# A change to a kernel

A Trainium2 kernel in Tile for eight cores. Each change is traced through the code before it is run; then its result is given, and at the end why.

## The inputs

From the reference program:

~~~python
kernel_name = 'mk_seq_postln_d1_jaxref_r8_237d5a'
~~~

The reference program's inputs, by name, type and shape, before any split over the cores:

~~~text
L0_attn_x: bfloat16 [2, 1024, 512]
L0_attn_wq: bfloat16 [512, 512]
L0_attn_wk: bfloat16 [512, 512]
L0_attn_wv: bfloat16 [512, 512]
L0_attn_wo: bfloat16 [512, 512]
L0_ffn_ln_w: bfloat16 [512]
L0_ffn_gate_w: bfloat16 [1792, 512]
L0_ffn_up_w: bfloat16 [1792, 512]
L0_ffn_down_w: bfloat16 [512, 1792]
~~~

## The kernel

This version passes the check below.

~~~python
from contextlib import ExitStack
import numpy as np
import concourse.bass as bass
from concourse import mybir
BF = mybir.dt.bfloat16
F32 = mybir.dt.float32
I32 = mybir.dt.int32
AF = mybir.ActivationFunctionType
ALU = mybir.AluOpType
AX = mybir.AxisListType
GROUPS = [list(range(8))]
PSUM = bass.MemoryType.PSUM
EPS = 1e-5
NEG = -1e30
SHIFT = 64.0
FLOOR = 72.0
BOUND = 1.05
ROUNDS = ((0, 2), (1, 3))
NW = 256 + 3 * 896
CHUNKS = (0, 2, 1, 3)
def input_shard_spec():
    hg = ("core_a", "core_b")
    return {
        "L0_attn_wq": (hg, None),
        "L0_attn_wk": (hg, None),
        "L0_attn_wv": (hg, None),
        "L0_attn_wo": (hg, "hbm"),
        "L0_ffn_ln_w": (hg,),
        "L0_ffn_gate_w": ("hbm", hg),
        "L0_ffn_up_w": ("hbm", hg),
        "L0_ffn_down_w": (hg, "hbm"),
    }
def _tables():
    t = np.arange(1024, dtype=np.float64)
    rows = np.stack([np.cos(t), np.sin(t), -np.sin(t)])
    return np.ascontiguousarray(rows.reshape(3, 8, 128).transpose(2, 0, 1).reshape(128, 24)).astype(np.float32)
class Step:
    def __init__(self, name, eng, dur, deps, fn, acq, rel, lat):
        self.name, self.eng, self.dur, self.deps, self.fn, self.acq, self.rel, self.lat = name, eng, dur, deps, fn, acq, rel, lat
class Plan:
    SYNC = 0.14
    def __init__(self, slots):
        self.slots = dict(slots)
        self.steps = {}
        self.uses = {}
        self.soft = []
        self.bonus = {}
    def add(self, name, eng, dur, deps=(), fn=None, acq=(), rel=(), lat=0.0):
        assert name not in self.steps, name
        eng = eng if isinstance(eng, dict) else {eng: dur}
        for d in deps:
            assert d in self.steps, (name, d)
        self.steps[name] = Step(name, eng, min(eng.values()), tuple(deps), fn, tuple(acq), tuple(rel), lat)
        for k in rel:
            self.uses[k] = self.uses.get(k, 0) + 1
    def order(self):
        steps = list(self.steps.values())
        rank = {}
        users = {s.name: [] for s in steps}
        for s in steps:
            for d in s.deps:
                users[d].append(s.name)
        for a, b in self.soft:
            users[a].append(b)
        left = {s.name: len(users[s.name]) for s in steps}
        before = {s.name: list(s.deps) for s in steps}
        for a, b in self.soft:
            before[b].append(a)
        ready = [s.name for s in steps if not left[s.name]]
        topo = []
        while ready:
            n = ready.pop()
            topo.append(self.steps[n])
            for d in before[n]:
                left[d] -= 1
                if not left[d]:
                    ready.append(d)
        assert len(topo) == len(steps)
        for s in topo:
            rank[s.name] = s.dur + s.lat + self.SYNC + max([rank[u] for u in users[s.name]], default=0.0)
        for n, b in self.bonus.items():
            rank[n] += b
        free_at = {e: 0.0 for s in steps for e in s.eng}
        done, where, tag_of, out = {}, {}, {}, []
        free = dict(self.slots)
        uses = dict(self.uses)
        releases = []
        pending = sorted(steps, key=lambda s: -rank[s.name])
        now = 0.0
        while pending:
            for t, k in [r for r in releases if r[0] <= now]:
                releases.remove((t, k))
                uses[k] -= 1
                if uses[k] == 0:
                    free[tag_of[k]] += 1
            moved = False
            for s in pending:
                engs = [e for e in s.eng if free_at[e] <= now]
                if not engs or any(d not in done for d in s.deps):
                    continue
                e = min(engs, key=lambda e: s.eng[e])
                if any(done[d] + (0.0 if where[d] == e else self.SYNC) > now + 1e-9 for d in s.deps):
                    continue
                need = {}
                for tag, _ in s.acq:
                    need[tag] = need.get(tag, 0) + 1
                if any(free[t] < n for t, n in need.items()):
                    continue
                for tag, k in s.acq:
                    free[tag] -= 1
                    tag_of[k] = tag
                end = now + s.eng[e]
                free_at[e] = end
                done[s.name], where[s.name] = end + s.lat, e
                releases += [(end + self.SYNC, k) for k in s.rel]
                out.append((now, s, e))
                pending.remove(s)
                moved = True
                break
            if not moved:
                nxt = [t for t in free_at.values() if t > now] + [t for t, _ in releases if t > now]
                nxt += [t + d for t in done.values() for d in (0.0, self.SYNC) if t + d > now + 1e-9]
                assert nxt, ("stuck", [s.name for s in pending][:20])
                now = min(nxt)
        return out
def kernel(tc, ins, outs):
    nc = tc.nc
    x = ins["L0_attn_x"]
    wq, wk, wv, wo = (ins["L0_attn_w" + s] for s in "qkvo")
    lnw, gw, uw, dw = (ins["L0_ffn_" + s] for s in ("ln_w", "gate_w", "up_w", "down_w"))
    out = outs[0]
    tab_d = nc.inline_tensor(_tables(), name="rope_tab")
    with ExitStack() as st:
        cst = st.enter_context(tc.tile_pool(name="cst", bufs=1))
        wk_pool = st.enter_context(tc.tile_pool(name="work", bufs=2))
        pp = st.enter_context(tc.tile_pool(name="probs", bufs=6))
        ps_sc = st.enter_context(tc.tile_pool(name="ps_sc", bufs=2, space=PSUM))
        ps_pv = st.enter_context(tc.tile_pool(name="ps_pv", bufs=1, space=PSUM))
        ps_mm = st.enter_context(tc.tile_pool(name="ps_mm", bufs=3, space=PSUM))
        warm = cst.tile([1, 2], F32, name="warm")
        nc.vector.memset(warm[:], 0.0)
        zer = cst.tile([128, 272], BF, name="zer")
        nc.vector.memset(zer[:], 0.0)
        nc.scalar.activation(warm[:, 0:1], warm[:, 1:2], AF.Exp)
        pid = nc.sync.partition_id()
        bat = pid % 2
        xt_in = [cst.tile([128, 2, 512], BF, name=f"xin{c}") for c in range(4)]
        wqkv_n = cst.tile([128, 3, 512], BF, name="wqkv_n")
        for i, w in enumerate((wq, wk, wv)):
            nc.scalar.dma_start(out=wqkv_n[:, i, :], in_=w[:, :])
        tab = cst.tile([128, 3, 8], F32, name="tab")
        for c in range(4):
            nc.sync.dma_start(
                out=xt_in[c][:],
                in_=x[bass.ds(bat, 1), c * 256:(c + 1) * 256, :].rearrange("o (j p) f -> p (o j) f", p=128),
            )
            if c == 0:
                nc.scalar.dma_start(out=tab[:], in_=tab_d[:, :].rearrange("p (a b) -> p a b", a=3))
        lnw1 = cst.tile([128, 1], BF, name="lnw1")
        nc.sync.dma_start(out=lnw1[:], in_=lnw[:].rearrange("(p o) -> p o", o=1))
        wo_n = cst.tile([128, 256], BF, name="wo_n")
        nc.sync.dma_start(out=wo_n[:], in_=wo[:, :])
        gu_n = cst.tile([128, 2, 7, 128], BF, name="gu_n")
        nc.sync.dma_start(out=gu_n[:, 0], in_=gw[:, :].rearrange("(n p) c -> p n c", p=128))
        nc.sync.dma_start(out=gu_n[:, 1], in_=uw[:, :].rearrange("(n p) c -> p n c", p=128))
        d_n = cst.tile([128, 896], BF, name="d_n")
        nc.sync.dma_start(out=d_n[:], in_=dw[:, :])
        xres = []
        for r, chs in enumerate(ROUNDS):
            n = len(chs)
            t = cst.tile([64 * n, 512], BF, name=f"xres{r}")
            for b in range(2):
                for i, c in enumerate(chs):
                    o = (b * n + i) * 32
                    nc.sync.dma_start(out=t[o:o + 32, :], in_=x[b, bass.ds(pid * 32 + c * 256, 32), :])
            xres.append(t)
        ident = cst.tile([128, 128], BF, name="ident")
        nc.gpsimd.memset(ident[:], 1.0)
        nc.gpsimd.affine_select(ident[:], ident[:], pattern=[[1, 128]], compare_op=ALU.is_equal, fill=0.0, base=0, channel_multiplier=-1)
        aug = [cst.tile([128, 2, 2, 8, 32], BF, name=f"aug{i}") for i in range(4)]
        KT = cst.tile([128, 2, 4, 1024], BF, name="KT")
        nc.vector.memset(KT[:].rearrange("p a b c -> p (a b c)"), 0.0)
        V = cst.tile([128, 8, 8, 17], BF, name="V")
        def zero_aug(i):
            nc.gpsimd.memset(aug[i][:].rearrange("p a b h d -> p (a b h d)").bitcast(F32), 0.0)
            nc.gpsimd.memset(aug[i][:, :, 1, :, 16:17], 1.0)
        zero_aug(0)
        nc.gpsimd.memset(V[:, :, :, 16:17], 1.0)
        for i in range(1, 4):
            zero_aug(i)
        mskT = cst.tile([128, 2, 128], BF, name="mskT")
        nc.gpsimd.memset(mskT[:], 0.0)
        nc.gpsimd.affine_select(mskT[:], mskT[:], pattern=[[0, 2], [1, 128]], compare_op=ALU.is_ge, fill=NEG, base=0, channel_multiplier=-1)
        mskS = cst.tile([128, 2, 128], BF, name="mskS")
        nc.gpsimd.memset(mskS[:], 0.0)
        nc.gpsimd.affine_select(mskS[:], mskS[:], pattern=[[0, 2], [-1, 128]], compare_op=ALU.is_ge, fill=NEG, base=0, channel_multiplier=1)
        identf = cst.tile([128, 128], F32, name="identf")
        nc.gpsimd.tensor_copy(identf[:], ident[:])
        onesf = cst.tile([8, 128], F32, name="onesf")
        nc.gpsimd.memset(onesf[:], 1.0)
        wT = cst.tile([128, 4, 384], BF, name="wT")
        n2 = cst.tile([128, 8, 16], F32, name="n2")
        QTs = [cst.tile([128, 2, 256], BF, name=f"QT{c}") for c in range(4)]
        QAs = [cst.tile([128, 2, 256], BF, name=f"QA{c}") for c in range(2)]
        flag = cst.tile([1, 1], I32, name="flag")
        wsh = cst.tile([128, NW], BF, name="wsh")
        WT = cst.tile([128, 8, NW], BF, name="WT")
        lw = cst.tile([128, 1], F32, name="lw")
        T = {}
        plan = Plan({"mm": 3, "sc": 2, "pv": 1, "P": 6, "xT": 3, "sq": 4, "A": 3})
        add = plan.add
        def copy(e, o, i):
            (nc.scalar.copy if e == "ACT" else nc.vector.tensor_copy)(o, i)
        def ps_tile(tag, shape, dt, name):
            return {"mm": ps_mm, "sc": ps_sc, "pv": ps_pv}[tag].tile(shape, dt, tag=tag, name=name)
        for nm, t in (("w", 2.6), ("x0", 3.4), ("x1", 4.2), ("x2", 5.0), ("x3", 7.3), ("wo", 5.6), ("g", 6.8), ("u", 8.6), ("d", 9.3)):
            add("ld_" + nm, "DMA_" + nm, t)
        def f(e):
            T["w"] = ps = ps_tile("sc", [128, 4, 4, 128], BF, "ps_w")
            for i in range(3):
                for k in range(4):
                    nc.tensor.transpose(ps[:, i, k, :], wqkv_n[:, i, k * 128:(k + 1) * 128], ident[:])
        add("W", "PE", 1.3, ["ld_w"], f, acq=[("sc", "w")])
        for r in range(2):
            def f(e, r=r):
                copy(e, wT[:, :, r * 128:(r + 1) * 128].rearrange("p k (i m) -> p i k m", i=2),
                     T["w"][:, 0:2].rearrange("p i k (m r) -> p i k m r", r=2)[:, :, :, :, r])
            add(f"We{r}", {"ACT": 0.48, "DVE": 0.6}, 0, ["W"], f, rel=["w"])
        add("We2", {"ACT": 0.48, "DVE": 0.6}, 0, ["W"], lambda e: copy(e, wT[:, :, 256:384], T["w"][:, 2]), rel=["w"])
        for c in range(4):
            def f(e, c=c):
                T["x", c] = ps = ps_tile("mm", [128, 4, 256], BF, f"ps_x{c}")
                for k in range(4):
                    for j in range(2):
                        nc.tensor.transpose(ps[:, k, j * 128:(j + 1) * 128], xt_in[c][:, j, k * 128:(k + 1) * 128], ident[:])
                T["xT", c] = wk_pool.tile([128, 4, 256], BF, tag="xT", bufs=3, name=f"xT{c}")
            add(f"xT{c}", "PE", 0.8 if c == 0 else 0.48, [f"ld_x{c}"], f, acq=[("mm", f"x{c}"), ("xT", f"xT{c}")])
            for h in range(2):
                add(f"xE{c}{h}", {"ACT": 0.48, "DVE": 0.33}, 0, [f"xT{c}"],
                    lambda e, c=c, h=h: copy(e, T["xT", c][:, 2 * h:2 * h + 2], T["x", c][:, 2 * h:2 * h + 2]), rel=[f"x{c}"])
            tag = "sc" if c == 0 else "mm"
            for j in range(2):
                blk = 2 * c + j
                def f(e, c=c, j=j, blk=blk, tag=tag):
                    T["q", blk] = pq = ps_tile(tag, [128, 512], F32, f"ps_q{blk}")
                    for k in range(4):
                        nc.tensor.matmul(pq[:, 0:384], T["xT", c][:, k, j * 128:(j + 1) * 128], wT[:, k, :], start=(k == 0), stop=(k == 3))
                add(f"Q{blk}", "PE", 0.8, ["We0", "We1", "We2", f"xE{c}0", f"xE{c}1"], f, acq=[(tag, f"q{blk}")], rel=[f"xT{c}"])
                def f(e, blk=blk):
                    T["A", blk] = wk_pool.tile([128, 256], F32, tag="rotA", bufs=3, name=f"rotA{blk}")
                    nc.scalar.activation(T["A", blk][:], T["q", blk][:, 0:256], AF.Copy, scale=tab[:, 0, blk:blk + 1])
                add(f"A{blk}", "ACT", 0.36, [f"Q{blk}"], f, acq=[("A", f"A{blk}")])
                def f(e, c=c, j=j, blk=blk):
                    pq, A = T["q", blk], T["A", blk]
                    agv = aug[c][:, j].rearrange("p s h d -> p (s h) d")
                    nc.vector.scalar_tensor_tensor(
                        agv[:, :, 0:8], pq[:, 128:256].rearrange("p (m i) -> p m i", i=8), tab[:, 2, blk:blk + 1],
                        A[:, 0:128].rearrange("p (m i) -> p m i", i=8), op0=ALU.mult, op1=ALU.add)
                    nc.vector.scalar_tensor_tensor(
                        agv[:, :, 8:16], pq[:, 0:128].rearrange("p (m i) -> p m i", i=8), tab[:, 1, blk:blk + 1],
                        A[:, 128:256].rearrange("p (m i) -> p m i", i=8), op0=ALU.mult, op1=ALU.add)
                add(f"R{blk}", "DVE", 0.53, [f"A{blk}"], f, rel=[f"q{blk}", f"A{blk}"])
                add(f"V{blk}", {"ACT": 0.16, "DVE": 0.2}, 0, [f"Q{blk}"],
                    lambda e, blk=blk: copy(e, V[:, blk, :, 0:16], T["q", blk][:, 256:384].rearrange("p (h d) -> p h d", h=8)), rel=[f"q{blk}"])
                lo = 0 if c > 1 else 8
                def f(e, c=c, j=j, blk=blk, lo=lo):
                    agv = aug[c][:, j].rearrange("p s h d -> p (s h) d")
                    T["sq", blk] = sq = wk_pool.tile([128, 16, 16], F32, tag="sq", bufs=4, name=f"sq{blk}")
                    nc.gpsimd.tensor_mul(sq[:, lo:, :], agv[:, lo:, 0:16], agv[:, lo:, 0:16])
                add(f"S{blk}", "POOL", 0.4 if lo else 0.65, [f"R{blk}"], f, acq=[("sq", f"sq{blk}")])
                add(f"N{blk}", "DVE", 0.2 if lo else 0.34, [f"S{blk}"],
                    lambda e, blk=blk, lo=lo: nc.vector.tensor_reduce(n2[:, blk, lo:], T["sq", blk][:, lo:, :], axis=AX.X, op=ALU.add),
                    rel=[f"sq{blk}"])
            def f(e, c=c):
                T["k", c] = ps = ps_tile("mm", [128, 2, 256], BF, f"ps_kT{c}")
                for j in range(2):
                    for g in range(2):
                        nc.tensor.transpose(
                            ps[:, g, j * 128:(j + 1) * 128],
                            aug[c][:, j, 1, 4 * g:4 * g + 4, :].rearrange("p h d -> p (h d)"), ident[:])
            add(f"K{c}", "PE", 0.28, [f"R{2 * c}", f"R{2 * c + 1}"], f, acq=[("mm", f"k{c}")])
            for h in range(4):
                add(f"Ke{c}_{h}", {"ACT": 0.48, "DVE": 0.33}, 0, [f"K{c}"],
                    lambda e, c=c, h=h: copy(e, KT[32 * h:32 * h + 32, :, h, c * 256:(c + 1) * 256], T["k", c][32 * h:32 * h + 32]), rel=[f"k{c}"])
        def q_transpose(c, nm):
            ps = ps_tile("mm", [128, 2, 256], BF, f"ps_q{nm}{c}")
            for j in range(2):
                for g in range(2):
                    nc.tensor.transpose(
                        ps[:, g, j * 128:(j + 1) * 128],
                        aug[c][:, j, 0, 4 * g:4 * g + 4, :].rearrange("p h d -> p (h d)"), ident[:])
            return ps
        def add_q(c, nm, dst, deps):
            def f(e):
                T["q" + nm, c] = q_transpose(c, nm)
            add(f"Q{nm}{c}", "PE", 0.28, deps, f, acq=[("mm", f"q{nm}{c}")])
            add(f"Q{nm}e{c}", {"ACT": 0.48, "DVE": 0.33}, 0, [f"Q{nm}{c}"], lambda e: copy(e, dst[:], T["q" + nm, c][:]), rel=[f"q{nm}{c}"])
        def head_mm(o, lhsT, rhs, start):
            nc.tensor.matmul(o, lhsT, rhs, start=start, stop=True, skip_group_check=True)
        def k_ready(c):
            return [f"Ke{c}_{h}" for h in range(4)]
        def rowmax_units(c, j):
            nblk = 2 * c + j + 1
            for k0 in range(0, nblk, 4):
                W = 128 * min(4, nblk - k0)
                for gs in ([(0, 1)] if W <= 256 else [(0,), (1,)]):
                    for p in range(2):
                        yield k0, W, 128 * k0 + W == 128 * nblk, gs, p
        def rowmax_mm(sc, QT, j, k0, W, diag, gs, p):
            n = len(gs)
            v = sc[:, :, 0:n * W].rearrange("p e (g w) -> p e g w", g=n)
            if diag:
                for e in range(2):
                    nc.tensor.matmul(v[:, e, :, W - 128:W], ident[:], mskS[:, 0:n, :], start=True, stop=True, skip_group_check=True)
            for i, g in enumerate(gs):
                for e in range(2):
                    head_mm(v[:, e, i, :], QT[:, g, j * 128:(j + 1) * 128], KT[:, g, 2 * p + e, k0 * 128:k0 * 128 + W], not diag)
            return v
        def rowmax_reduce(mx, v, gs, p):
            nc.vector.tensor_reduce(
                mx[:, gs[0]:gs[0] + len(gs), 2 * p:2 * p + 2].rearrange("p g e -> p e g"), v, axis=AX.X, op=ALU.max)
        def lower(c, j, mx):
            nc.vector.tensor_tensor(
                aug[c][:, j, 0, :, 16], aug[c][:, j, 0, :, 16], mx.rearrange("p g h -> p (g h)"), op=ALU.subtract)
        for c in range(2):
            add_q(c, "a", QAs[c], [f"R{2 * c}", f"R{2 * c + 1}"])
            for j in range(2):
                mx = cst.tile([128, 2, 4], F32, name=f"mx{c}{j}")
                names = []
                for u, unit in enumerate(rowmax_units(c, j)):
                    nm = f"m{c}{j}{u}"
                    def f(e, c=c, j=j, unit=unit, nm=nm):
                        T[nm] = rowmax_mm(ps_tile("sc", [128, 2, 512], F32, nm), QAs[c], j, *unit)
                    cols = len(unit[3]) * unit[1] * 2
                    add("M" + nm, "PE", 0.13 * (1 + unit[2]) + cols / 1950 - 0.1, [f"Qae{c}"] + [n for i in range(c + 1) for n in k_ready(i)], f, acq=[("sc", nm)])
                    add("X" + nm, "DVE", 0.07 + cols / 960, ["M" + nm],
                        lambda e, nm=nm, mx=mx, unit=unit: rowmax_reduce(mx, T[nm], *unit[3:]), rel=[nm])
                    names.append("X" + nm)
                add(f"L{c}{j}", "DVE", 0.08, names, lambda e, c=c, j=j, mx=mx: lower(c, j, mx))
            add_q(c, "b", QTs[c], [f"L{c}0", f"L{c}1"])
        def small(name, shape, dt=F32):
            return cst.tile(shape, dt, name=name)
        kh, km, kd, nq, sd = small("kh", [128, 8]), small("km", [8, 1]), small("kd", [8, 8]), small("nq", [128, 4, 8]), small("sd", [128, 4, 8], I32)
        smx, mn, m1 = small("smx", [128, 2, 2, 8]), small("mn", [128, 1]), small("m1", [1, 1])
        add("B0", "DVE", 0.14, [f"N{b}" for b in range(8)],
            lambda e: nc.vector.tensor_reduce(kh[:], n2[:, :, 8:16].rearrange("p b h -> p h b"), axis=AX.X, op=ALU.max))
        def f(e):
            T["pk"] = ps_tile("mm", [8, 128], F32, "ps_k")
            nc.tensor.transpose(T["pk"][:], kh[:], identf[:])
        add("B1", "PE", 0.2, ["B0"], f, acq=[("mm", "pk")])
        def f(e):
            nc.vector.reduce_max(km[:], T["pk"][:], axis=AX.X)
            nc.vector.tensor_scalar(kd[:], identf[0:8, 0:8], km[:], None, op0=ALU.mult)
        add("B2", "DVE", 0.45, ["B1"], f, rel=["pk"])
        def f(e):
            T["pb"] = ps_tile("mm", [128, 8], F32, "ps_kb")
            nc.tensor.matmul(T["pb"][:], onesf[:], kd[:], start=True, stop=True)
        add("B3", "PE", 0.15, ["B2"], f, acq=[("mm", "pb")])
        def f(e):
            nc.vector.tensor_tensor(nq[:], n2[:, 4:8, 0:8], T["pb"][:].unsqueeze(1).to_broadcast([128, 4, 8]), op=ALU.mult)
            nc.vector.tensor_scalar(sd[:], nq[:].bitcast(I32), 0.5, float(0x1FBD1DF5), op0=ALU.mult, op1=ALU.add)
            for c in (2, 3):
                nc.vector.tensor_scalar(
                    aug[c][:, :, 0, :, 16], sd[:, 2 * c - 4:2 * c - 2, :].bitcast(F32), -BOUND, 4.0 * SHIFT, op0=ALU.mult, op1=ALU.add)
        add("B4", "DVE", 0.6, ["B3"], f, rel=["pb"])
        for c in (2, 3):
            add_q(c, "b", QTs[c], ["B4"])
        for p in range(2):
            def f(e, p=p):
                T["ps", p] = ps = ps_tile("sc", [128, 2, 512], F32, f"ps_s{p}")
                for o in range(8):
                    QT, j, g = QTs[2 + o // 4], o // 2 % 2, o % 2
                    for i in range(2):
                        head_mm(ps[:, i, o * 32:o * 32 + 32], QT[:, g, j * 128:(j + 1) * 128], KT[:, g, 2 * p + i, 0:32], True)
            add(f"B5{p}", "PE", 0.42, ["Qbe2", "Qbe3"] + k_ready(0), f, acq=[("sc", f"ps{p}")])
            add(f"B6{p}", "DVE", 0.6, [f"B5{p}"],
                lambda e, p=p: nc.vector.tensor_reduce(
                    smx[:, p], T["ps", p][:, :, 0:256].rearrange("p e (a k) -> p e a k", k=32), axis=AX.X, op=ALU.max),
                rel=[f"ps{p}"])
        add("B7", "DVE", 0.1, ["B60", "B61"],
            lambda e: nc.vector.tensor_reduce(mn[:], smx[:].rearrange("p a e b -> p (a e b)"), axis=AX.X, op=ALU.min))
        def f(e):
            T["pm"] = ps_tile("mm", [1, 128], F32, "ps_m")
            nc.tensor.transpose(T["pm"][:], mn[:], identf[:])
        add("B8", "PE", 0.15, ["B7"], f, acq=[("mm", "pm")])
        def f(e):
            nc.vector.tensor_reduce(m1[:], T["pm"][:], axis=AX.X, op=ALU.min)
            nc.vector.tensor_scalar(flag[:], m1[:], -4.0 * FLOOR, None, op0=ALU.is_lt)
        add("B9", "DVE", 0.4, ["B8"], f, rel=["pm"])
        ENG = mybir.EngineType
        def f(e):
            need = nc.values_load(flag[:], engines=[ENG.PE, ENG.DVE], min_val=0, max_val=1)
            with tc.If(need > 0):
                sc = ps_tile("sc", [128, 2, 512], F32, "sc_if")
                mxs = cst_if.tile([128, 2, 2, 4], F32, name="mx_if")
                for c in (2, 3):
                    for j in range(2):
                        for unit in rowmax_units(c, j):
                            rowmax_reduce(mxs[:, min(unit[0], 1)], rowmax_mm(sc, QTs[c], j, *unit), *unit[3:])
                        nc.vector.tensor_max(mxs[:, 0], mxs[:, 0], mxs[:, 1])
                        lower(c, j, mxs[:, 0])
                    nc.vector.tensor_copy(QTs[c][:], q_transpose(c, "f")[:])
        cst_if = cst
        add("IFv", "DVE", 1.5, ["B9"], None, acq=[("sc", "if"), ("mm", "if2")])
        add("IF", "PE", 1.7, ["B9"], f, rel=["if", "if2"])
        add("IFe", "DVE", 0.3, ["IF", "IFv"], None)
        def woT(k):
            return WT[:, :, 0:256].rearrange("p (n h) (a c) -> p h a n c", h=2, a=2)[:, k // 2, k % 2]
        def guT(s, k, i):
            o = 256 + s * 896 + (i % 7) * 128
            return WT[:, 2 * k + i // 7, o:o + 128]
        def dT(i):
            o = 2048 + (i % 7) * 128
            return WT[:].rearrange("p (n h) f -> p h n f", h=2)[:, i // 7, :, o:o + 128]
        add("lw", "POOL", 0.1, ["ld_wo"], lambda e: nc.gpsimd.tensor_copy(lw[:], lnw1[:]))
        def add_w(nm, n, src, o, scale, dep):
            def f(e):
                T["w" + nm] = ps = ps_tile("mm", [128, n * 128], BF, "ps_w" + nm)
                for i in range(n):
                    nc.tensor.transpose(ps[:, i * 128:(i + 1) * 128], src(i), ident[:])
            add("w" + nm, "PE", 0.07 * n, [dep], f, acq=[("mm", "w" + nm)])
            def f(e):
                if e == "ACT":
                    nc.scalar.activation(wsh[:, o:o + n * 128], T["w" + nm][:], AF.Copy, scale=scale)
                else:
                    nc.vector.tensor_scalar(wsh[:, o:o + n * 128], T["w" + nm][:], scale, None, op0=ALU.mult)
            add("we" + nm, {"ACT": 0.06 + n * 0.108, "DVE": 0.06 + n * 0.08}, 0, ["w" + nm, "lw"], f, rel=["w" + nm])
        add_w("o", 2, lambda i: wo_n[:, i * 128:(i + 1) * 128], 0, 1.0, "ld_wo")
        add_w("g", 7, lambda i: gu_n[:, 0, i, :], 256, lw[:], "ld_g")
        add_w("u", 7, lambda i: gu_n[:, 1, i, :], 1152, lw[:], "ld_u")
        add_w("d", 7, lambda i: d_n[:, i * 128:(i + 1) * 128], 2048, 0.5, "ld_d")
        send = [cst.tile([128, 8, len(cs), 32], BF, name=f"send{r}") for r, cs in enumerate(ROUNDS)]
        recv = [cst.tile([128, 8, len(cs), 32], BF, name=f"recv{r}") for r, cs in enumerate(ROUNDS)]
        osb = [cst.tile([64 * len(cs), 512], BF, name=f"osb{r}") for r, cs in enumerate(ROUNDS)]
        gath = [cst.tile([64 * len(cs), 8, 512], BF, name=f"gath{r}") for r, cs in enumerate(ROUNDS)]
        cc_box = []
        def exchange_weights(e):
            cc = cc_box[0]
            inc = cc.remote_dma_broadcast_einops(WT[:], wsh[:], remote_sem=cc.sems[6], repeat="R p f -> S p R f")
            cc.wait_inc(cc.sems[6], inc, acquire=[WT[:]])
        def exchange_in(r):
            cc = cc_box[0]
            inc = cc.remote_dma_broadcast_einops(
                recv[r][:].rearrange("p s c t -> p s (c t)"), send[r][:].rearrange("p s c t -> p s (c t)"),
                remote_sem=cc.sems[r], rearrange="R p S t -> S p R t")
            cc.wait_inc(cc.sems[r], inc, acquire=[recv[r][:]])
        def exchange_out(r):
            cc = cc_box[0]
            inc = cc.remote_dma_broadcast_einops(gath[r][:], osb[r][:], remote_sem=cc.sems[3 + r], repeat="R p f -> S p R f")
            cc.wait_inc(cc.sems[3 + r], inc, acquire=[gath[r][:]])
            n = len(ROUNDS[r])
            for b in range(2):
                for i, c in enumerate(ROUNDS[r]):
                    o = (b * n + i) * 32
                    nc.sync.dma_start(
                        out=out[b, c * 256:(c + 1) * 256, :].rearrange("(s t) f -> t s f", t=32),
                        in_=gath[r][o:o + 32, :, :])
        add("wx", "POOL", 0.1, ["weo", "weg", "weu", "wed"], exchange_weights, lat=18.5)
        def scores(c, kp, g, ps):
            diag = kp == c
            scs = [ps_tile("sc", [128, 2, 512], F32, f"sc{c}_{kp}_{g}_{p}") for p in ps]
            if diag:
                for sc in scs:
                    for e in range(2):
                        nc.tensor.matmul(
                            sc[:, e, :].rearrange("p (a b) -> p a b", a=2)[:, :, 0:128], ident[:], mskT[:],
                            start=True, stop=True, skip_group_check=True)
            for i in range(2):
                kb = 2 * kp + i
                q0 = 128 if (diag and i == 1) else 0
                for p, sc in zip(ps, scs):
                    for e in range(2):
                        head_mm(sc[:, e, i * 256:i * 256 + 256 - q0], KT[:, g, 2 * p + e, kb * 128:kb * 128 + 128], QTs[c][:, g, q0:256], not diag)
            return scs
        def add_attention(c):
            gate = [f"Qbe{c}"] + (["IF", "IFe"] if c > 1 else [])
            last = None
            exps = T.setdefault("exps", [])
            for kp in [c] + list(range(c)):
                diag = kp == c
                W = 384 if diag else 512
                for g in range(2):
                    for ps in [(0,), (1,)]:
                        nm = f"{c}{kp}{g}{ps[0]}"
                        def f(e, kp=kp, g=g, ps=ps):
                            for p, sc in zip(ps, scores(c, kp, g, ps)):
                                T["s", c, kp, g, p] = sc
                        prev = [T["last_s"]] if "last_s" in T else []
                        T["last_s"] = "s" + nm
                        add("s" + nm, "PE", 0.66 if diag else 0.53, gate + prev + k_ready(kp) + k_ready(c), f,
                            acq=[("sc", f"s{c}{kp}{g}{p}") for p in ps])
                        for p in ps:
                            key = f"{c}{kp}{g}{p}"
                            def f(e, kp=kp, g=g, p=p, W=W):
                                T["P", c, kp, g, p] = P = pp.tile([128, 2, 512], BF, tag="P", name=f"P{c}_{kp}_{g}_{p}")
                                nc.scalar.activation(P[:, :, 0:W], T["s", c, kp, g, p][:, :, 0:W], AF.Exp, scale=0.25)
                            if exps:
                                plan.soft.append((exps[-1], "e" + key))
                            exps.append("e" + key)
                            add("e" + key, "ACT", 0.05 + 2 * W / 1200, ["s" + nm], f, acq=[("P", "P" + key)], rel=["s" + key])
                            def f(e, kp=kp, g=g, p=p, diag=diag):
                                P, pv = T["P", c, kp, g, p], T["pv", c]
                                for i in range(2):
                                    for h in range(2):
                                        hd = 4 * g + 2 * p + h
                                        for q in range(2):
                                            if diag and i == 1 and q == 0:
                                                continue
                                            col = i * 256 + (0 if (diag and i == 1) else q * 128)
                                            nc.tensor.matmul(
                                                pv[:, q, hd, :], P[:, h, col:col + 128], V[:, 2 * kp + i, hd, :],
                                                start=False, stop=True, skip_group_check=True)
                            if last is None:
                                def z(e):
                                    T["pv", c] = pv = ps_tile("pv", [128, 2, 8, 17], F32, f"pv{c}")
                                    nc.tensor.matmul(pv[:].rearrange("p a b d -> p (a b d)"), zer[:, 0:128], zer[:], start=True, stop=True, skip_group_check=True)
                                add(f"z{c}", "PE", 0.14, gate, z, acq=[("pv", f"pv{c}")])
                                last = []
                            add("v" + key, "PE", 0.15 if diag else 0.19, ["e" + key, f"z{c}", f"V{2 * kp}", f"V{2 * kp + 1}"], f, rel=["P" + key])
                            last.append("v" + key)
            r = [c in cs for cs in ROUNDS].index(True)
            O = cst.tile([128, 2, 8, 16], BF, name=f"O{c}")
            rec = cst.tile([128, 2, 8], F32, name=f"rec{c}")
            def f(e):
                pv = T["pv", c]
                nc.vector.reciprocal(rec[:], pv[:, :, :, 16])
                nc.vector.tensor_tensor(O[:], pv[:, :, :, 0:16], rec[:].unsqueeze(3).to_broadcast([128, 2, 8, 16]), op=ALU.mult)
            add(f"f{c}", "DVE", 0.65, last, f, rel=[f"pv{c}"])
            def f(e):
                T["o", c] = po = ps_tile("mm", [128, 8, 32], BF, f"ps_o{c}")
                for q in range(2):
                    nc.tensor.transpose(po[:, 4 * q:4 * q + 4, :].rearrange("p s t -> p (s t)"), O[:, q].rearrange("p h d -> p (h d)"), ident[:])
            add(f"ft{c}", "PE", 0.14, [f"f{c}"], f, acq=[("mm", f"o{c}")])
            add(f"fe{c}", {"ACT": 0.27, "DVE": 0.2}, 0, [f"ft{c}"],
                lambda e: copy(e, send[r][:, :, ROUNDS[r].index(c), :], T["o", c][:]), rel=[f"o{c}"])
        def stats(ps, T, n, nm):
            sts = wk_pool.tile([128, 6], F32, tag="st" + nm[:1], name="st" + nm)
            nc.vector.bn_stats(sts[0:T], ps)
            mv = wk_pool.tile([128, 2], F32, tag="mv" + nm[:1], name="mv" + nm)
            nc.vector.bn_aggr(mv[0:T], sts[0:T])
            w = wk_pool.tile([128, 4, n], F32, tag="ve" + nm[:1], name="ve" + nm)[0:T]
            v, hv, y, t = (w[:, i, :] for i in range(4))
            for i, (m, e) in enumerate(((1.0, EPS), (1.0 + EPS, EPS * EPS))[0:n]):
                nc.vector.tensor_scalar(v[:, i:i + 1], mv[0:T, 1:2], m, e, op0=ALU.mult, op1=ALU.add)
            nc.vector.tensor_scalar(y.bitcast(I32), v.bitcast(I32), -0.5, float(0x5F3759DF), op0=ALU.mult, op1=ALU.add)
            nc.vector.tensor_scalar(hv, v, -0.5, None, op0=ALU.mult)
            for _ in range(2):
                for i in range(n):
                    nc.vector.scalar_tensor_tensor(t[:, i:i + 1], y[:, i:i + 1], y[:, i:i + 1], hv[:, i:i + 1], op0=ALU.mult, op1=ALU.mult)
                nc.vector.scalar_tensor_tensor(y, t, 1.5, y, op0=ALU.add, op1=ALU.mult)
            return y, mv[0:T, 0:1]
        def add_ffn(r):
            n = len(ROUNDS[r])
            Tn = 64 * n
            last = r == len(ROUNDS) - 1
            W = {}
            add(f"xi{r}", "POOL", 0.1, [f"fe{c}" for c in ROUNDS[r]], lambda e: exchange_in(r), lat=1.7)
            def f(e):
                W["y"] = py = ps_tile("mm", [128, 512], F32, f"ps_y{r}")
                nc.tensor.matmul(py[0:Tn], ident[0:Tn, 0:Tn], xres[r][:], start=True, stop=False)
                for k in range(4):
                    nc.tensor.matmul(py[0:Tn], recv[r][:, 2 * k:2 * k + 2].rearrange("p b c t -> p (b c t)"), woT(k), start=False, stop=(k == 3))
            add(f"y{r}", "PE", 1.35, [f"xi{r}", "wx"], f, acq=[("mm", f"y{r}")])
            def f(e):
                W["r"], W["m"] = stats(W["y"][0:Tn], Tn, 2, f"a{r}")
            add(f"sa{r}", "DVE", 2.52, [f"y{r}"], f)
            nx = cst.tile([Tn, 512], BF, name=f"nx{r}")
            x1 = cst.tile([Tn, 512], BF, name=f"x1{r}")
            nb = cst.tile([Tn, 2], F32, name=f"nb{r}")
            add(f"nb{r}", "DVE", 0.13, [f"sa{r}"],
                lambda e: nc.vector.tensor_scalar(nb[:, 0:1], W["r"][:, 1:2], W["m"], -1.0, op0=ALU.mult, op1=ALU.mult))
            add(f"nxa{r}", "ACT", 0.45, [f"nb{r}"],
                lambda e: nc.scalar.activation(nx[:, 256:512], W["y"][0:Tn, 256:512], AF.Identity, scale=W["r"][:, 1:2], bias=nb[:, 0:1]), rel=[f"y{r}"])
            add(f"nxb{r}", "DVE", 0.45, [f"nb{r}"],
                lambda e: nc.vector.tensor_scalar(nx[:, 0:256], W["y"][0:Tn, 0:256], W["m"], W["r"][:, 1:2], op0=ALU.subtract, op1=ALU.mult), rel=[f"y{r}"])
            add(f"x1{r}", "DVE", 0.72, [f"nxb{r}"],
                lambda e: nc.vector.tensor_scalar(x1[:], W["y"][0:Tn], W["m"], W["r"][:, 0:1], op0=ALU.subtract, op1=ALU.mult), rel=[f"y{r}"])
            def f(e):
                W["t"] = pt = ps_tile("mm", [128, 4, Tn], BF, f"ps_nx{r}")
                for k in range(4):
                    nc.tensor.transpose(pt[:, k, :], nx[:, k * 128:(k + 1) * 128], ident[0:Tn, 0:Tn])
            add(f"nt{r}", "PE", 0.25, [f"nxa{r}", f"nxb{r}"], f, acq=[("mm", f"nt{r}")])
            nxT = cst.tile([128, 4, Tn], BF, name=f"nxT{r}")
            add(f"ne{r}", {"ACT": 0.06 + Tn / 300, "DVE": 0.07 + Tn / 480}, 0, [f"nt{r}"], lambda e: copy(e, nxT[:], W["t"][:]), rel=[f"nt{r}"])
            aT = cst.tile([128, 14, Tn], BF, name=f"aT{r}")
            step = 4 if n == 2 else 7
            mmt = 0.068 if n == 2 else 0.048
            groups = []
            for i0 in range(0, 14, step):
                m = min(step, 14 - i0)
                k_ = f"{r}_{i0}"
                for s, nm in ((0, "g"), (1, "u")):
                    def f(e, s=s, nm=nm, i0=i0, m=m):
                        W[nm, i0] = pg = ps_tile("mm", [128, step, Tn], F32, f"ps_{nm}{r}{i0}")
                        for i in range(m):
                            for k in range(4):
                                nc.tensor.matmul(pg[:, i, :], guT(s, k, i0 + i), nxT[:, k, :], start=(k == 0), stop=(k == 3))
                    add(nm + k_, "PE", mmt * 4 * m, [f"ne{r}", "wx"] + ([f"g{k_}"] if s else []), f, acq=[("mm", nm + k_)])
                def f(e, i0=i0, m=m):
                    W["th", i0] = th = wk_pool.tile([128, step, Tn], F32, tag="th", bufs=3, name=f"th{r}{i0}")
                    nc.scalar.activation(th[:, 0:m], W["g", i0][:, 0:m], AF.Tanh, scale=0.5)
                add("th" + k_, "ACT", 0.05 + m * Tn / 1200, ["g" + k_], f)
                def f(e, i0=i0, m=m):
                    th = W["th", i0]
                    nc.vector.scalar_tensor_tensor(th[:, 0:m], th[:, 0:m], 1.0, W["g", i0][:, 0:m], op0=ALU.add, op1=ALU.mult)
                add("tg" + k_, "DVE", 0.07 + m * Tn / 960, ["th" + k_], f, rel=["g" + k_])
                add("au" + k_, "DVE", 0.07 + m * Tn / 960, ["tg" + k_, "u" + k_],
                    lambda e, i0=i0, m=m: nc.vector.tensor_mul(aT[:, i0:i0 + m, :], W["th", i0][:, 0:m], W["u", i0][:, 0:m]), rel=["u" + k_])
                groups.append((i0, m, k_))
            for gi, (i0, m, k_) in enumerate(groups):
                def f(e, gi=gi, i0=i0, m=m):
                    if gi == 0:
                        W["y2"] = ps_tile("mm", [128, 512], F32, f"ps_y2{r}")
                        nc.tensor.matmul(W["y2"][0:Tn], ident[0:Tn, 0:Tn], x1[:], start=True, stop=False)
                    for i in range(i0, i0 + m):
                        nc.tensor.matmul(W["y2"][0:Tn], aT[:, i, :], dT(i), start=False, stop=(i == 13))
                deps = ["au" + k_, f"x1{r}", "u" + groups[-1][2]] + ([f"d{r}_{gi - 1}"] if gi else [])
                add(f"d{r}_{gi}", "PE", 0.265 * (m + (gi == 0)), deps, f, acq=[("mm", f"y2{r}")] if gi == 0 else [])
            def f(e):
                W["r2"], W["m2"] = stats(W["y2"][0:Tn], Tn, 1, f"b{r}")
                nc.vector.tensor_scalar(nb[:, 1:2], W["r2"], W["m2"], -1.0, op0=ALU.mult, op1=ALU.mult)
            add(f"sb{r}", "DVE", 2.45, [f"d{r}_{len(groups) - 1}"], f)
            add(f"oa{r}", "ACT", 0.45, [f"sb{r}"],
                lambda e: nc.scalar.activation(osb[r][:, 256:512], W["y2"][0:Tn, 256:512], AF.Identity, scale=W["r2"], bias=nb[:, 1:2]), rel=[f"y2{r}"])
            add(f"ob{r}", "DVE", 0.45, [f"sb{r}"],
                lambda e: nc.vector.tensor_scalar(osb[r][:, 0:256], W["y2"][0:Tn, 0:256], W["m2"], W["r2"], op0=ALU.subtract, op1=ALU.mult), rel=[f"y2{r}"])
            add(f"xo{r}", "POOL", 0.1, [f"oa{r}", f"ob{r}"], lambda e: exchange_out(r), lat=5.2 + 2.2 * n)
        for c in CHUNKS:
            add_attention(c)
        for r in range(len(ROUNDS)):
            add_ffn(r)
        with tc.collective(replica_groups=GROUPS, shared_outs=[t[:] for t in recv + gath + [WT]], sems=7) as cc:
            cc_box.append(cc)
            order = plan.order()
            with tc.manual_schedule(engines={ENG.PE, ENG.Activation, ENG.DVE, ENG.Pool}):
                dm = ps_pv.tile([128, 272], F32, tag="pv", name="dummy")
                for _ in range(10):
                    nc.tensor.matmul(dm[:], zer[:, 0:128], zer[:], start=True, stop=True, skip_group_check=True)
                for t, s, e in order:
                    if s.fn is not None:
                        s.fn(e)
~~~

## The check

Each version is built for the chip and then run in the instruction-level simulator with its race detector on. The run must end, and the outputs must be finite and agree with the reference within bounds. A version can fail by a data race, a semaphore race, a deadlock, NaN or inf, wrong values, a read of memory that it has not written, or a refusal by the build. The simulator fills memory that was never written with NaN and refuses most reads of bytes that still belong to an earlier tile. Tile gives a tile its slot at its first write; tiles of one tag take their slots in the order in which the code first writes them, while other ready work may be reordered; a deadlock over slots is found when the kernel is built.

## Change 1, to the kernel above

~~~diff
--- before.py
+++ after.py
@@ -15,8 +15,9 @@
 SHIFT = 64.0
 FLOOR = 72.0
 BOUND = 1.05
-ROUNDS = ((0, 2), (1, 3))
+ROUNDS = ((0, 2), (1,), (3,))
 NW = 256 + 3 * 896
+VMASK = ()
 CHUNKS = (0, 2, 1, 3)
 def input_shard_spec():
     hg = ("core_a", "core_b")
@@ -401,8 +402,8 @@
                         lower(c, j, mxs[:, 0])
                     nc.vector.tensor_copy(QTs[c][:], q_transpose(c, "f")[:])
         cst_if = cst
-        add("IFv", "DVE", 1.5, ["B9"], None, acq=[("sc", "if"), ("mm", "if2")])
-        add("IF", "PE", 1.7, ["B9"], f, rel=["if", "if2"])
+        add("IFv", "DVE", 1.5, ["B9"], None)
+        add("IF", "PE", 1.7, ["B9"], f, acq=[("sc", "if"), ("mm", "if2")], rel=["if", "if2"])
         add("IFe", "DVE", 0.3, ["IF", "IFv"], None)
         def woT(k):
             return WT[:, :, 0:256].rearrange("p (n h) (a c) -> p h a n c", h=2, a=2)[:, k // 2, k % 2]
@@ -459,7 +460,7 @@
         def scores(c, kp, g, ps):
             diag = kp == c
             scs = [ps_tile("sc", [128, 2, 512], F32, f"sc{c}_{kp}_{g}_{p}") for p in ps]
-            if diag:
+            if diag and c not in VMASK:
                 for sc in scs:
                     for e in range(2):
                         nc.tensor.matmul(
@@ -470,7 +471,7 @@
                 q0 = 128 if (diag and i == 1) else 0
                 for p, sc in zip(ps, scs):
                     for e in range(2):
-                        head_mm(sc[:, e, i * 256:i * 256 + 256 - q0], KT[:, g, 2 * p + e, kb * 128:kb * 128 + 128], QTs[c][:, g, q0:256], not diag)
+                        head_mm(sc[:, e, i * 256:i * 256 + 256 - q0], KT[:, g, 2 * p + e, kb * 128:kb * 128 + 128], QTs[c][:, g, q0:256], not diag or c in VMASK)
             return scs
         def add_attention(c):
             gate = [f"Qbe{c}"] + (["IF", "IFe"] if c > 1 else [])
@@ -487,7 +488,7 @@
                                 T["s", c, kp, g, p] = sc
                         prev = [T["last_s"]] if "last_s" in T else []
                         T["last_s"] = "s" + nm
-                        add("s" + nm, "PE", 0.66 if diag else 0.53, gate + prev + k_ready(kp) + k_ready(c), f,
+                        add("s" + nm, "PE", 0.4 if diag and c in VMASK else 0.66 if diag else 0.53, gate + prev + k_ready(kp) + k_ready(c), f,
                             acq=[("sc", f"s{c}{kp}{g}{p}") for p in ps])
                         for p in ps:
                             key = f"{c}{kp}{g}{p}"
@@ -497,7 +498,14 @@
                             if exps:
                                 plan.soft.append((exps[-1], "e" + key))
                             exps.append("e" + key)
-                            add("e" + key, "ACT", 0.05 + 2 * W / 1200, ["s" + nm], f, acq=[("P", "P" + key)], rel=["s" + key])
+                            src = "s" + nm
+                            if diag and c in VMASK:
+                                def mk(e, kp=kp, g=g, p=p):
+                                    v = T["s", c, kp, g, p][:].rearrange("p e (a b) -> p e a b", a=2)[:, :, :, 0:128]
+                                    nc.vector.tensor_tensor(v, v, mskT[:].unsqueeze(1).to_broadcast([128, 2, 2, 128]), op=ALU.add)
+                                src = "k" + key
+                                add(src, "DVE", 0.6, ["s" + nm], mk)
+                            add("e" + key, "ACT", 0.05 + 2 * W / 1200, [src], f, acq=[("P", "P" + key)], rel=["s" + key])
                             def f(e, kp=kp, g=g, p=p, diag=diag):
                                 P, pv = T["P", c, kp, g, p], T["pv", c]
                                 for i in range(2):
~~~

### Trace

1. The diff, hunk by hunk.
- Constants: `ROUNDS = ((0, 2), (1,), (3,))` makes three rounds. It touches `xres`, `send`, `recv`, `osb`, `gath`, `nx`, `x1`, `nb`, `nxT`, `aT`, the `r` indices, `cc.sems`, and the tags `st*`, `mv*`, `ve*`, `th` and `mm`. `VMASK = ()` is new.
- `IFv`/`IF`: the planner's acquisition of `("sc","if")` and `("mm","if2")` moves from `IFv` to `IF`.
- `scores`: the mask matmul is conditional on `c not in VMASK`, and the `head_mm` start flag gains `or c in VMASK`.
- Attention steps: a different duration under VMASK, and a new DVE step `k...` under VMASK, with `src` as the dependency of `e...`.

2. VMASK. `c in VMASK` is False for every c. `if diag and c not in VMASK` reduces to `if diag`, and `not diag or c in VMASK` reduces to `not diag`. The duration is `0.66 if diag else 0.53` as before. `mk` is never defined or added, and `src` is `"s" + nm`. The last three hunks change nothing.

3. Semaphores. `exchange_in` uses `cc.sems[r]`: 0, 1, 2. `exchange_out` uses `cc.sems[3 + r]`: 3, 4, 5. The weights use `cc.sems[6]`. With `sems=7` all seven are distinct, so no wait can be met by another exchange's increment. Had the offset been 2, round 2's input and round 0's output would have met; it is 3. Closed.

4. Round indices. `[c in cs for cs in ROUNDS].index(True)` gives 0→0, 2→0, 1→1, 3→2. The `send[r]` column is `ROUNDS[r].index(c)`: 0, 1, 0, 0. Each `send` byte is written: `fe0` and `fe2` fill both columns of `send0`, `fe1` fills `send1`, `fe3` fills `send2`. `xi{r}` depends on exactly those.

5. Shapes for n = 1, Tn = 64. `xres1` is [64, 512], with o = 0 and 32 for b = 0, 1. `recv[r][:, 2k:2k+2]` is [128, 2, 1, 32], which flattens to 64 columns in order (b, c, t), the same row order as `xres`. `py[0:64]` takes `ident[0:64, 0:64]` as its first operand, so K = 64 on both sides. `pt` is [128, 4, 64] BF. `gath[r][o:o + 32]` covers rows 0..63, and the output DMA writes rows `c*256 + s*32 + t`, which matches the `xres` load at `pid*32 + c*256`. Chunks 0, 2, 1, 3 are all stored.

6. FFN groups at n = 1: `step` = 7, so i0 = 0 and 7, with m = 7 each. `ps_g` is [128, 7, 64] F32 = 1792 bytes, inside one 2 KiB bank. Does each `start=(k == 0)` damage a neighbour in the bank? By the Trainium skill (PSUM page), the first matmul clears written-bits over the bank, not data; column i's four matmuls end before i+1 starts, so no open sum is lost. `stop=(i == 13)` falls in the second group, and `dT(i)` and `guT` use `i0 + i` up to 13. Correct.

7. Space. The largest growth is `gath`: formerly 2 × 8192, now 3 × 8192 bytes per partition, since 64 partitions still cost the full width. Others: `xres`, `osb`, `nx`, `x1` +1024 each; `send`, `recv`, `nxT`, `aT` unchanged in sum. Main totals: WT 47104, wsh 5888, KT 16384, V 2176, aug 8192, xin 8192, weights about 12000, QT/QA 6144, gath 24576, P 12288, work tags about 19500, the rest about 31000. That is near 193000 bytes against about 208 KiB = 212992. The slack is nearly 20 KB. PSUM: sc 2 × 2 banks, pv 1, mm 3 = 8, unchanged.

8. The IF move. Is a slot now taken without accounting? `IF` emits `sc_if` and two `mm` tiles in its own `fn`, so acquiring at `IF` matches the place of the first write. `tag_of["if"]` is set in the same step that releases it, so no key is missing whichever of `IFv` and `IF` comes first. `IFe` still depends on both, and chunks 2 and 3 gate on `IF` and `IFe`. The planner counts one slot for the two `mm` tiles inside, as it did before the change; the first is read by `tensor_copy(QTs[2])` before the second transpose. In the planner `IF` waits for one free sc and one free mm, whose holders release without needing `IF`.

9. Tags that the planner does not count. `sta`/`mva`/`vea` and the b set have bufs=2 and now three users. The third, `sa2`, needs `mva0` (released by `nxb0`, `x10` and `nb0`) or `mva1` released. `sa2` waits for chunk 3's sixteen exponentials of about 0.9 after chunk 1, well after `x10`, which `d0_0` needs. `sb2` likewise comes long after `oa0` and `ob0`. No cycle appears.

10. `th` has bufs=3 and is also uncounted. Formerly round 1 waited for chunk 3; now round 1 waits only for chunk 1, and `wx` (lat 18.5) holds round 0 back, so rounds 0 and 1 may overlap. Can a fourth `th` be placed on ACT with three still unread by `au`, and `tg` of the fourth before the needed `au` on DVE? Rough ranks for round 0: g0 20.9, u0 19.5, g4 19.4, g12 18.9, u12 18.3, g8 18.2, u4 18.1, u8 16.9. Round 1: g0 18.7, g7 18.0, u0 17.2, u7 16.6. Merged on PE: g0, u0, g4, g12, r1 g0, u12, g8, u4, r1 g7, r1 u0, u8, r1 u7.

11. Live counts along that order: after r1 `th0` the live ones are th4, th12 and r1 th0, with `au0` already done. `u12` is followed by a short `au12` (about 0.34) while g8 takes 1.09 on PE, so th8 is the third again. `u4` and `au4` precede r1 th7, again three. A brief fourth would only stall ACT unless its `tg` preceded the freeing `au` on DVE or that `au` waited, through another queue, for work behind the stalled `th`. The three mm slots also throttle g. The estimate closes this narrowly; the exact order is not computable by hand.

12. Planner liveness: the `mm` holders y, nt, g, u and o release after steps that acquire no further mm; `d{r}_0` takes y2 only after the last group's u. The assert "stuck" has no evident path.

13. Pool order over cores. All cores run the same order from the same static planner, so a Pool wait in `xo0` before `xi1` finds the same sends on every peer. PE, ACT and DVE work for the awaited exchange precedes it in emission order. Buffers are written once by each exchange, so no reuse race arises. Whether a 64-byte remote run meets a builder rule, the Trainium skill does not say.

14. Weighing. Indices, shapes, semaphores and space close by arithmetic; VMASK is inert; the IF move puts the acquisition at the place of the first write. The riskiest new access is the `th` slot reuse under overlapping rounds, closed only narrowly by the estimate in step 11, with three mm slots throttling g and u. A slot deadlock at build is the remaining possible fault. The forecast is a pass.

Verdict before the run: it passes the check (chance of passing: 78 in 100).

### Result

The version deadlocked.

~~~text
concourse.bass_interp.DeadlockException: Deadlock detected!
Tile mvb2_2013 (needed by I-2014, InstBNStatsAggregate from kernel.py::548) is waiting for a slot of tag 'mvb' of pool 'work' (bufs=2); all of that tag's slots are held by mvb0_1979, mvb1_1999.
If the tiles on a line above must be live at the same time, raise bufs= for their tag or give some of them another tag.
Core 0, ins I-2016, InstTensorScalarPtr from kernel.py::552 deadlocked waiting for instruction I-2014, InstBNStatsAggregate from kernel.py::548 to complete in instruction I-2016
Core 0, ins I-2017, InstTensorScalarPtr from kernel.py::553 deadlocked waiting for instruction I-2016, InstTensorScalarPtr from kernel.py::552 to complete in instruction I-2017
Core 0, ins I-2018, InstTensorScalarPtr from kernel.py::554 deadlocked waiting for instruction I-2016, InstTensorScalarPtr from kernel.py::552 to complete in instruction I-2018
Core 0, ins I-2018, InstTensorScalarPtr from kernel.py::554 deadlocked waiting for instruction I-2017, InstTensorScalarPtr from kernel.py::553 to start in instruction I-2018
Core 0, ins I-2019, InstTensorScalarPtr from kernel.py::557 deadlocked waiting for instruction I-2018, InstTensorScalarPtr from kernel.py::554 to complete in instruction I-2019
Core 0, ins I-2019, InstTensorScalarPtr from kernel.py::557 deadlocked waiting for instruction I-2017, InstTensorScalarPtr from kernel.py::553 to complete in instruction I-2019
Core 0, ins I-2020, InstTensorScalarPtr from kernel.py::558 deadlocked waiting for instruction I-2017, InstTensorScalarPtr from kernel.py::553 to complete in instruction I-2020
Core 0, ins I-2020, InstTensorScalarPtr from kernel.py::558 deadlocked waiting for instruction I-2019, InstTensorScalarPtr from kernel.py::557 to complete in instruction I-2020
Core 0, ins I-2021, InstTensorScalarPtr from kernel.py::557 deadlocked waiting for instruction I-2018, InstTensorScalarPtr from kernel.py::554 to complete in instruction I-2021
Core 0, i
~~~

## Trying a fix

Tag `mvb` has two slots in pool `work`, held by `mvb0` and `mvb1`, while `bn_aggr` of `sb2` (I-2014) wants one for `mvb2`. Three entries in `ROUNDS` made `stats` a third user. `mvb0` is last read by `ob0`, on DVE, whose order the planner fixes without counting this tag. By `order()`, `sb1` and `sb2` rank 10.82 (2.45 + 0.14 + 8.23), `ob0` 10.43 and `ob1` 8.23. Hence `sb2`, when ready, likely goes ahead of both, and its slot waits for a read queued behind it. Step 9 asserted the opposite order. The message is cut; its printed I-2016 to I-2021 only follow. One repair is a slot per round. `veb` has the same readers and `mva`, `vea`, `sta`, `stb` the same count, so all three calls in `stats` take it; the rounds stay.

~~~diff
--- before.py
+++ after.py
@@ -543,9 +543,9 @@
                 lambda e: copy(e, send[r][:, :, ROUNDS[r].index(c), :], T["o", c][:]), rel=[f"o{c}"])
         def stats(ps, T, n, nm):
-            sts = wk_pool.tile([128, 6], F32, tag="st" + nm[:1], name="st" + nm)
+            sts = wk_pool.tile([128, 6], F32, tag="st" + nm[:1], bufs=len(ROUNDS), name="st" + nm)
             nc.vector.bn_stats(sts[0:T], ps)
-            mv = wk_pool.tile([128, 2], F32, tag="mv" + nm[:1], name="mv" + nm)
+            mv = wk_pool.tile([128, 2], F32, tag="mv" + nm[:1], bufs=len(ROUNDS), name="mv" + nm)
             nc.vector.bn_aggr(mv[0:T], sts[0:T])
-            w = wk_pool.tile([128, 4, n], F32, tag="ve" + nm[:1], name="ve" + nm)[0:T]
+            w = wk_pool.tile([128, 4, n], F32, tag="ve" + nm[:1], bufs=len(ROUNDS), name="ve" + nm)[0:T]
             v, hv, y, t = (w[:, i, :] for i in range(4))
             for i, (m, e) in enumerate(((1.0, EPS), (1.0 + EPS, EPS * EPS))[0:n]):
~~~

Each `stats` tag is used once per round, so three slots leave no tile waiting for another. The planner's order is untouched. Space grows by one small tile for each of six tags, 112 bytes of data, or 192 if each is padded to 32, against the estimated slack of nearly 20 KB. The remaining risk is a second fault behind the first: `th` is also uncounted, and the values and exchanges of three rounds have not yet been shown correct. Its tiles all precede `sb2`, which makes this unlikely. Chance of passing: 86 in 100.

The patched version passed the check.

The passing run confirms that the missing third slot was the fault; the patched version was not run on a chip. The patch cures it, keeps all three rounds and the planner's order, and gives up at most 192 bytes. No run tested the `sts` and `w` lines alone. "`veb` has the same readers" is false: `oa` on ACT also reads `W["r2"]`, and not the `mv` tile. `th` stays uncounted.

## Why change 1 failed

The rule comes from the message and the code: under a fixed engine order, a tile beyond its tag's slots needs a release that waits neither behind its first write in the same queue nor, through another queue, for that write. The planner's slot table has no entry for the tags of `stats`, so nothing keeps its order within their slots. Before the change, two rounds made two tiles per tag, and two tiles fit two slots in any order.

On a chip. The build stops while the instructions are being ordered, so no program exists and nothing reaches a chip.

The trace in hindsight. Step 9 named the right tags and then closed them falsely: "`sb2` likewise comes long after `oa0` and `ob0`. No cycle appears." It assumed that readiness follows chunk order, and never compared the ranks that the planner gives `ob0` and `sb2`. Step 10 itself noted that `wx` with `lat=18.5` holds round 0 back so that rounds can overlap, which undercuts step 9. The three `mm` slots do not prevent it either, since `y20`, `y21` and `y22` fit in exactly three.

Step 9 also treated the b set together: `oa0` matters for tag `veb` but not for `mvb`, whose readers through `W["m2"]` are the write of `nb[:, 1:2]` inside `sb0`, and `ob0`. Its "sixteen exponentials of about 0.9" are twelve of about 0.90 and four of 0.69.

Step 12 checked the planner's counted tags, which cannot show a deadlock on an uncounted one. Step 13 speaks of "a Pool wait in `xo0`", which is false: `cc.wait_inc` as called here executes nothing on Pool, and later accesses of the buffers in `acquire=` wait. This has no part in the deadlock. Step 14 then ranked `th` as the riskiest reuse; the patched version passed with `th` left at `bufs=3`.

To carry over. When a change adds a round to a kernel whose order comes from its own planner, list each pool tag missing from the planner's slot table. Where users now exceed `bufs`, check in the order that the planner emits, for which ranks are a first guide, that some earlier tile's last reads, on whatever engine, neither stand behind the new first write nor wait for it through another queue.
